# A change to a kernel

A Trainium2 kernel in raw Bass. Each change is traced through the code before it is run; then its result is given, and at the end why.

## The reference

~~~python
import numpy as np
import jax
import jax.numpy as jnp
def _softmax(x, axis=-1):
    return jax.nn.softmax(x, axis=axis)
def _gelu(x):
    return jax.nn.gelu(x, approximate=True)
def _silu(x):
    return jax.nn.silu(x)
def _sigmoid(x):
    return jax.nn.sigmoid(x)
def _layernorm(x, axis=-1, eps=1e-5):
    m = jnp.mean(x, axis=axis, keepdims=True)
    v = jnp.var(x, axis=axis, keepdims=True)
    return (x - m) / jnp.sqrt(v + eps)
def _scatter_add(tgt, idx, src, axis=0):
    return tgt.at[idx].add(src)
def _segment_sum(src, seg, n):
    return jax.ops.segment_sum(src, seg, n)
kernel_name = 'mk_conv_seq_d1_conv_nhwc768_1cf10e'
def setup_inputs(seed: int = 0):
    np.random.seed(seed)
    _w = jnp.asarray
    def _rec_inputs():
        import jax
        import jax.numpy as jnp
        _gk = jax.random.key(seed)
        x = -4.65e-05 + 0.9999 * jax.random.normal(jax.random.fold_in(_gk, 1), (1, 256, 256, 768), jnp.float32)
        return x
    x = _rec_inputs()
    def _L0_conv_setup():
        import jax, jax.numpy as jnp
        import numpy as np
        SPARSITY_THRESHOLD = 0.01
        HARD_THRESH_FRAC = 1.0
        def softshrink(x, lam):
            return jnp.where(x > lam, x - lam, jnp.where(x < -lam, x + lam, jnp.zeros_like(x)))
        def compl_mul_add_act(a, b, c):
            tmp = jnp.einsum('bxykis,kiot->stbxyko', a, b)
            real = tmp[0, 0] - tmp[1, 1]
            imag = tmp[1, 0] + tmp[0, 1]
            return jnp.stack([real, imag], axis=-1) + c
        key = jax.random.key(seed)
        k = jax.random.split(key, 5)
        B, H, W, C = (1, 256, 256, 768)
        nb, bs, factor = (8, 96, 1)
        scale = 0.02
        return {'x': jax.random.normal(k[0], (B, H, W, C), dtype=jnp.float32), 'w1': scale * jax.random.normal(k[1], (nb, bs, bs * factor, 2), dtype=jnp.float32), 'b1': scale * jax.random.normal(k[2], (nb, bs * factor, 2), dtype=jnp.float32), 'w2': scale * jax.random.normal(k[3], (nb, bs * factor, bs, 2), dtype=jnp.float32), 'b2': scale * jax.random.normal(k[4], (nb, bs, 2), dtype=jnp.float32)}
    _L0_conv_all = _L0_conv_setup()
    _L0_conv_in = {k: v for k, v in _L0_conv_all.items() if k in ('w1', 'b1', 'w2', 'b2', )}
    del _L0_conv_all
    return {
        "x": x,
        "L0_conv_w1": _L0_conv_in["w1"],
        "L0_conv_b1": _L0_conv_in["b1"],
        "L0_conv_w2": _L0_conv_in["w2"],
        "L0_conv_b2": _L0_conv_in["b2"],
    }
def reference(x, L0_conv_w1, L0_conv_b1, L0_conv_w2, L0_conv_b2):
    import jax
    import jax.numpy as jnp
    def _L0_conv_ref(x, w1, b1, w2, b2):
        import jax, jax.numpy as jnp
        import numpy as np
        SPARSITY_THRESHOLD = 0.01
        HARD_THRESH_FRAC = 1.0
        def softshrink(x, lam):
            return jnp.where(x > lam, x - lam, jnp.where(x < -lam, x + lam, jnp.zeros_like(x)))
        def compl_mul_add_act(a, b, c):
            tmp = jnp.einsum('bxykis,kiot->stbxyko', a, b)
            real = tmp[0, 0] - tmp[1, 1]
            imag = tmp[1, 0] + tmp[0, 1]
            return jnp.stack([real, imag], axis=-1) + c
        bias = x
        dtype = x.dtype
        B, H, W, C = x.shape
        nb, bs = (w1.shape[0], w1.shape[1])
        total_modes = H // 2 + 1
        kept_modes = int(total_modes * HARD_THRESH_FRAC)
        lo = total_modes - kept_modes
        hi = min(total_modes + kept_modes, H)
        xf = jnp.fft.rfft2(x.astype(jnp.float32), axes=(1, 2), norm='ortho')
        xf = xf.reshape(B, H, W // 2 + 1, nb, bs)
        xs = jnp.stack([xf.real, xf.imag], axis=-1)
        sub = xs[:, lo:hi, :kept_modes]
        o1 = jax.nn.relu(compl_mul_add_act(sub, w1, b1))
        o2 = jnp.zeros_like(xs).at[:, lo:hi, :kept_modes].set(compl_mul_add_act(o1, w2, b2))
        o2 = softshrink(o2, SPARSITY_THRESHOLD)
        xc = (o2[..., 0] + 1j * o2[..., 1]).reshape(B, H, W // 2 + 1, C)
        out = jnp.fft.irfft2(xc, s=(H, W), axes=(1, 2), norm='ortho').astype(dtype)
        return out + bias
    def _gn(v, G=32, eps=1e-5):
        B_, H_, W_, C_ = v.shape
        g = v.reshape(B_, H_, W_, G, C_ // G)
        m = jnp.mean(g, axis=(1, 2, 4), keepdims=True)
        s = jnp.var(g, axis=(1, 2, 4), keepdims=True)
        return ((g - m) / jnp.sqrt(s + eps)).reshape(v.shape)
    def _ln_c(v, eps=1e-6):
        m = jnp.mean(v, axis=-1, keepdims=True)
        s = jnp.var(v, axis=-1, keepdims=True)
        return (v - m) / jnp.sqrt(s + eps)
    def _ln_t(v, eps=1e-5):
        m = jnp.mean(v, axis=-1, keepdims=True)
        s = jnp.var(v, axis=-1, keepdims=True)
        return (v - m) / jnp.sqrt(s + eps)
    def _to_tokens(v):
        B_, H_, W_, C_ = v.shape
        return v.reshape(B_, H_ * W_, C_)
    def _from_tokens(t, like):
        return t.reshape(like.shape)
    x = _L0_conv_ref(x, L0_conv_w1, L0_conv_b1, L0_conv_w2, L0_conv_b2)
    return x
_drawn_inputs = setup_inputs
def setup_inputs(seed=0):
    import zlib
    import numpy as np
    out = dict(_drawn_inputs(seed))
    spreads = {}
    factors = {'L0_conv_b1': 8.0}
    for name, (base, spread) in spreads.items():
        noise = np.random.default_rng([zlib.crc32(name.encode()), seed]).standard_normal(out[name].shape)
        drawn = base * np.exp(spread * noise) if base else spread * noise
        out[name] = jnp.asarray(drawn.astype(out[name].dtype))
    for name, factor in factors.items():
        out[name] = (out[name] * factor).astype(out[name].dtype)
    return out
~~~

## The kernel

This version passes the check below. Parts that the changes do not touch are left out, as marked.

~~~python
from contextlib import ExitStack
import numpy as np
import concourse.bass as bass
from concourse import mybir
ALU = mybir.AluOpType
ACT = mybir.ActivationFunctionType
F32 = mybir.dt.float32
F32R = mybir.dt.float32r
LAMBDA = float(np.float32(0.01))
SIDE = 256
HALF = SIDE // 2
CHANNELS = 768
BLOCK = 96
NBLOCKS = CHANNELS // BLOCK
GROUPS = 4
GC = CHANNELS // GROUPS
PAIR = 2 * GC
KX = HALF + 1
UNITS = GROUPS * KX
STEPS = 2 * UNITS
QUAD = HALF // 2
WUNITS = GROUPS * QUAD
PITCH = HALF * PAIR + 1024
LEAD = 2
LAG = 6
DMA = 16
LOOP_FROM, LOOPS = 12, 27
SP_FROM, SP_LOOPS = 14, 26
class Index:
    def __init__(self, first, reg=None, stride=0):
        self.first, self.reg, self.stride, self.slot = first, reg, stride, first % 2
    def count(self, times=1, plus=0):
        value = times * self.first + plus
        return value if self.reg is None else self.reg * (times * self.stride) + value
    def uses(self, plus, dmas):
        value = dmas * DMA * (self.first // 2 + plus)
        return value if self.reg is None else self.reg * (dmas * DMA * self.stride // 2) + value
    def __add__(self, n):
        return Index(self.first + n, self.reg, self.stride)
    def __sub__(self, n):
        return self + -n
def group_of(unit):
    return unit // KX
def forward_at(g, u, b, reg):
    pos = 2 * u + b + 4 * LEAD
    if g < GROUPS - 1 and pos // 4 < QUAD + LEAD:
        return Index(QUAD * (g + 1) + pos // 4, reg, 2), pos % 4
    return None, 0
def inverse_at(g, u, b, reg):
    pos = 2 * (u - LAG) + b
    if g >= 1 and pos >= 0:
        return Index(QUAD * (g - 1) + pos // 4, reg, 2), pos % 4
    pos += 2 * KX
    if g >= 2 and pos < 4 * QUAD:
        return Index(QUAD * (g - 2) + pos // 4, reg, 2), pos % 4
    return None, 0
def walk(engine, unit, loop_from=LOOP_FROM, loops=LOOPS):
    for g in range(GROUPS):
        last = KX if g < GROUPS - 1 else (4 * QUAD) // 2 + LAG
        for u in range(loop_from):
            unit(g, u, None)
        with engine.Fori(0, loops) as r:
            for u in range(loop_from, loop_from + 4):
                unit(g, u, r)
        for u in range(loop_from + 4 * loops, last):
            unit(g, u, None)
def walk_w(engine, unit, first, start, end, last):
    for k in range(first, start):
        unit(Index(k))
    with engine.Fori(0, (end - start) // 2) as r:
        for k in range(start, start + 2):
            unit(Index(k, r, 2))
    for k in range(end, last):
        unit(Index(k))
def spectral_conv(nc, x, w1, b1, w2, b2, fwd_w, inv_w, fwd_h, inv_h, out):
    s1 = nc.dram_tensor("s1_scratch", (GROUPS, 2, HALF, PITCH), F32, kind="Internal").ap()
    s2 = nc.dram_tensor("s2_scratch", (GROUPS, 2, HALF, PITCH), F32, kind="Internal").ap()
    with ExitStack() as ctx:
        def sb(name, shape, dt=F32):
            return ctx.enter_context(nc.sbuf_tensor(name, shape, dt))
        def ps(name):
            return ctx.enter_context(nc.psum_tensor(name, [128, 512], F32))
        def sem(name):
            return ctx.enter_context(nc.semaphore(name))
# ... lines 85 to 87 left out
        wmov = sb("wmov", [128, 2, 2, 2, PAIR])
        wout = sb("wout", [128, 2, 2, 2, PAIR])
        vmov = sb("vmov", [128, 2, 2, 2, PAIR])
        xr = sb("xr", [128, 2, 2, 2, 2, GC])
        vev = sb("vev", [128, 2, PAIR])
        vw = sb("vw", [128, 2, 2, PAIR])
        vp = sb("vp", [128, 2, 2, 2, GC])
        yt = sb("yt", [128, 2, 2, 2, 2, GC])
# ... lines 96 to 102 left out
        above = sb("above", [128, 2, 2, 2 * BLOCK])
        shrunk = sb("shrunk", [128, 2, 2, 2 * BLOCK])
        shr_hi = sb("shr_hi", [128, 2, 2, 2, 2 * BLOCK], F32R)
        shr_lo = sb("shr_lo", [128, 2, 2, 2, 2 * BLOCK], F32R)
        sout = sb("sout", [128, 2, 2, 2, GC])
        fw = sb("fw", [128, 2, 128])
        iw = sb("iw", [128, 2, 2, 128])
        fh = sb("fh", [128, 2, 2, 4, 128], F32R)
        ih = sb("ih", [128, 2, 2, 128], F32R)
        m1 = sb("m1", [BLOCK + 1, 2, NBLOCKS, 3, BLOCK], F32R)
        m2 = sb("m2", [BLOCK + 1, 2, NBLOCKS, 3, BLOCK], F32R)
        minus2l = sb("minus2l", [128, 1])
        h_bank = [ps("h_bank0"), ps("h_bank1")]
        l1_bank, l2_bank = ps("l1_bank"), ps("l2_bank")
        ih_bank = [ps("ih_even"), ps("ih_odd")]
        fwd_bank, inv_bank = ps("fwd_bank"), ps("inv_bank")
        wconst_in, hconst_in, mlp_in = sem("wconst_in"), sem("hconst_in"), sem("mlp_in")
        prepared = sem("prepared")
        x_in = [sem("x_in0"), sem("x_in1")]
        hfold_done = [sem("hfold0_done"), sem("hfold1_done")]
        pfold_done = sem("pfold_done")
        wfold_done = sem("wfold_done")
        fwd_mm = sem("fwd_mm")
        fwd_out = sem("fwd_out")
# ... lines 127 to 133 left out
        above_done, shrunk_done = sem("above_done"), sem("shrunk_done")
        shr_hi_done, shr_lo_done = sem("shr_hi_done"), sem("shr_lo_done")
        ih_mm, ih_out = sem("ih_mm"), sem("ih_out")
# ... lines 137 to 142 left out
        vev_done = sem("vev_done")
        vw_done = sem("vw_done")
        vp_done = sem("vp_done")
        yt_rows = sem("yt_rows")
        yt_done = sem("yt_done")
        y_put = [sem("y_put0"), sem("y_put1")]
# ... lines 149 to 151 left out
        def tile_of(scratch, g, t, q):
            return scratch[g, t, q, 0:HALF * PAIR].rearrange("(h c) -> h c", h=HALF)
        def slots_of(scratch, g, t, row):
            return scratch[g, t].rearrange("(o k) c -> k o c", o=2)[:, :, bass.ts(row, PAIR)]
        def local(k):
            return k.count(1, -QUAD * (k.first // QUAD))
        def mirrored(k):
            if k.first % QUAD == 0:
                return HALF // 2
            value = HALF - k.first % QUAD
            return value if k.reg is None else k.reg * -k.stride + value
        def image(a, k, pair, hh):
            g = k.first // QUAD
            row = a[0, HALF * hh:HALF * (hh + 1)][mirrored(k) if pair else local(k)]
            return row.rearrange("(v w) c -> w v c", v=2)[:, :, g * GC:(g + 1) * GC]
        block = ctx.enter_context(nc.Block())
        @block.sync
        def _(sp):
            def load_rows(tile, k, landed):
                for pair in range(2):
                    for hh in range(2):
                        sp.dma_start(tile[:, k.slot, pair, hh], image(x, k, pair, hh)).then_inc(landed[k.slot], DMA)
            def store_s1(k):
                sp.wait_ge(fwd_out, k.count(4, 4))
                g = k.first // QUAD
                for t in range(2):
# ... lines 178 to 188 left out
            def fwd_unit(k):
                if k.first + 3 < WUNITS:
                    for pair in range(2):
                        sp.wait_ge(hfold_done[pair], k.count(1, 2))
                    load_rows(xt, k + 3, x_in)
                if 1 <= k.first < WUNITS + 1:
                    store_s1(k - 1)
            def load_sin(u):
                g = group_of(u.first)
                v = u.first - KX * g
                if v == 0:
                    for s in range(2):
                        sp.wait_ge(s1_put[s], 4 * DMA * QUAD // 2 * (g + 1))
                    sp.wait_ge(s1_edge, 2 * DMA * (g + 1))
                for t in range(2):
                    sp.dma_start(sin[:, u.slot, t], tile_of(s1, g, t, 0 if v < 2 else u.count(1, -1 - KX * g))) \
                        .then_inc(sin_in[u.slot], DMA)
            def store_s2(u):
# ... lines 207 to 209 left out
                if v >= 2:
                    for t in range(2):
                        sp.dma_start(tile_of(s2, g, t, u.count(1, -1 - KX * g)),
                                     sout[:, u.slot, t].rearrange("p e c -> p (e c)")).then_inc(s2_put[u.slot], DMA)
                    return
                re_at, im_at = tile_of(s2, g, v, 0), tile_of(s2, g, 1 - v, 0)
                sp.dma_start(re_at[0:64], sout[0:64, u.slot, 0].rearrange("p e c -> p (e c)")) \
                    .then_inc(s2_put[u.slot], DMA)
                sp.dma_start(im_at[65:128], sout[65:128, u.slot, 1].rearrange("p e c -> p (e c)")) \
                    .then_inc(s2_put[u.slot], DMA)
                sp.dma_start(re_at[64:65, 0:GC], sout[64:65, u.slot, 0, 0]).then_inc(s2_edge[u.slot], DMA)
                sp.dma_start(im_at[64:65, GC:], sout[64:65, u.slot, 1, 1]).then_inc(s2_edge[u.slot], DMA)
            def load_vmov(j):
                g = j.first // QUAD
                if j.first % QUAD == 0:
                    for s in range(2):
                        sp.wait_ge(s2_put[s], 2 * DMA * ((KX * (g + 1) + 1 - s) // 2))
                        sp.wait_ge(s2_edge[s], 2 * DMA * (g + 1))
                if j.first >= 2:
                    sp.wait_ge(inv_mm, j.count(4, -4))
                for t in range(2):
                    part = slice(64 * t, 64 * t + 64)
                    sp.dma_start(vmov[part, j.slot, 0], slots_of(s2, g, t, local(j))).then_inc(v_in[j.slot], DMA)
                    if j.first % QUAD:
                        sp.dma_start(vmov[part, j.slot, 1], slots_of(s2, g, 1 - t, local(j) + QUAD)) \
                            .then_inc(v_in[j.slot], DMA)
                    else:
                        sp.dma_start(vmov[part, j.slot, 1, :, 0:GC], slots_of(s2, g, t, QUAD)[:, :, 0:GC]) \
                            .then_inc(v_in[j.slot], DMA)
                        sp.dma_start(vmov[part, j.slot, 1, :, GC:], slots_of(s2, g, 1 - t, QUAD)[:, :, GC:]) \
                            .then_inc(v_edge, DMA)
            def store_y(j):
                sp.wait_ge(yt_done, j.count(1, 1))
                for pair in range(2):
                    for hh in range(2):
                        sp.dma_start(image(out, j, pair, hh), yt[:, j.slot, pair, hh]).then_inc(y_put[j.slot], DMA)
            def inv_unit(j):
                if (j.first + 1) % QUAD and j.first < WUNITS:
                    load_vmov(j + 1)
                if 1 <= j.first < WUNITS + 1:
                    if j.first >= 3:
                        sp.wait_ge(yt_done, j.count(1, -2))
                    load_rows(xr, j - 1, xr_in)
                if j.first >= 3:
                    store_y(j - 3)
            def unit(g, u, reg):
                at = Index(KX * g + u, reg, 4)
                if at.first + 2 < UNITS:
                    sp.wait_ge(sin_lo_done, at.count(2, 2))
                    load_sin(at + 2)
                if 4 <= at.first < UNITS + 4:
                    store_s2(at - 4)
                for b in range(2):
                    k, tile = forward_at(g, u, b, reg)
                    if k and tile == 0:
                        fwd_unit(k)
                    j, tile = inverse_at(g, u, b, reg)
                    if j and tile == 0:
                        inv_unit(j)
                if u == LAG - 1 and g >= 1:
                    load_vmov(Index(QUAD * (g - 1)))
            sp.dma_start(fw[:, :, :], fwd_w).then_inc(wconst_in, DMA)
            for k in range(2):
                load_rows(xt, Index(k), x_in)
# ... lines 274 to 281 left out
            sp.dma_start(raw_i[:, 0:512], inv_h).then_inc(hconst_in, DMA)
            sp.dma_start(iw[:, :, :, :], inv_w).then_inc(wconst_in, DMA)
            for pair in range(2):
                sp.wait_ge(hfold_done[pair], 1)
            load_rows(xt, Index(2), x_in)
            walk_w(sp, fwd_unit, 0, 2, QUAD - 4, QUAD + LEAD)
            sp.wait_ge(prepared, PREPARED)
            load_sin(Index(0))
            load_sin(Index(1))
            walk(sp, unit, SP_FROM, SP_LOOPS)
            first = WUNITS - QUAD
            load_vmov(Index(first))
            walk_w(sp, inv_unit, first, first + 4, WUNITS - 2, WUNITS + 3)
            for s in range(2):
                sp.wait_ge(y_put[s], 4 * DMA * WUNITS // 2)
        @block.tensor
        def _(pe):
            def forward_h(u, b):
                n = 2 * u.first + b
                if b == 0:
                    pe.wait_ge(sin_lo_done, u.count(2, 2))
                if n >= 2:
                    pe.wait_ge(spec_lo_done, u.count(2, b - 1))
                v = u.first - KX * group_of(u.first)
                plan = {0: ((0, 2), (1, 3)), 1: ((1, 2), (0, 3))}.get(v, ((0, 0), (1, 1)))
# ... lines 307 to 347 left out
            def inverse_h(u, b):
                v, e = (u - 2, 0) if b else (u - 3, 1)
                if e == 0:
                    pe.wait_ge(shr_lo_done, v.count(2, 2))
                if v.first >= 1:
                    pe.wait_ge(ih_out, v.count(2, e - 1))
                for p, (part, data) in enumerate(((0, shr_hi), (1, shr_hi), (0, shr_lo))):
                    mm = nc.tensor.matmul(ih_bank[e][:, 0:PAIR], ih[:, part, e], data[:, v.slot, e],
                                          start=p == 0, stop=p == 2)
                mm.then_inc(ih_mm, 1)
            def fwd_tile(k, tile):
                if tile == 0:
                    pe.wait_ge(wfold_done, k.count(2, 2))
                if 4 * k.first + tile >= 1:
                    pe.wait_ge(fwd_out, k.count(4, tile))
                nc.tensor.matmul(fwd_bank[:, 0:PAIR], fw[:, tile // 2], wmov[:, k.slot, tile // 2, tile % 2],
                                 start=True, stop=True).then_inc(fwd_mm, 1)
            def inv_tile(j, tile):
                form, o = tile // 2, tile % 2
                if tile == 0:
                    pe.wait_ge(v_in[j.slot], j.uses(1, 4))
                if o:
                    pe.wait_ge(vev_done, j.count(2, form + 1))
                elif 2 * j.first + form >= 1:
                    pe.wait_ge(vw_done, j.count(2, form))
                if form and j.first % QUAD == 0:
                    if o == 0:
                        pe.wait_ge(v_edge, 2 * DMA * (j.first // QUAD + 1))
                    nc.tensor.matmul(inv_bank[:, 0:GC], iw[:, 0, o], vmov[:, j.slot, 1, o, 0:GC],
                                     start=True, stop=True)
                    nc.tensor.matmul(inv_bank[:, GC:PAIR], iw[:, 1, o], vmov[:, j.slot, 1, o, GC:],
                                     start=True, stop=True).then_inc(inv_mm, 1)
                else:
                    nc.tensor.matmul(inv_bank[:, 0:PAIR], iw[:, form, o], vmov[:, j.slot, form, o],
                                     start=True, stop=True).then_inc(inv_mm, 1)
            def unit(g, u, reg):
                at = Index(KX * g + u, reg, 4)
                for b in range(2):
                    n = 2 * at.first + b
                    if n < STEPS:
                        forward_h(at, b)
                    if 1 <= n < STEPS + 1:
                        layer1(at, b)
                    if 5 <= n < STEPS + 5:
                        inverse_h(at, b)
                    k, tile = forward_at(g, u, b, reg)
                    if k and k.first < WUNITS:
                        fwd_tile(k, tile)
                    j, tile = inverse_at(g, u, b, reg)
                    if j:
                        inv_tile(j, tile)
                    if 2 <= n < STEPS + 2:
                        layer2(at, b)
            def fwd_alone(k):
                for tile in range(4):
                    fwd_tile(k, tile)
            def inv_alone(j):
                for tile in range(4):
                    inv_tile(j, tile)
            pe.wait_ge(wconst_in, 2 * DMA)
            walk_w(pe, fwd_alone, 0, 2, QUAD, QUAD + LEAD)
            pe.wait_ge(prepared, PREPARED)
            walk(pe, unit)
            first = WUNITS - QUAD
            walk_w(pe, inv_alone, first, first + 2, WUNITS, WUNITS)
        @block.scalar
        def _(act):
            def fwd_out_tile(k, tile):
                act.wait_ge(fwd_mm, k.count(4, tile + 1))
                if tile == 0 and k.first >= 2:
                    act.wait_ge(s1_put[k.slot], k.uses(0, 4))
                    if k.first % QUAD == 2:
                        act.wait_ge(s1_edge, 2 * DMA * (k.first // QUAD + 1))
                nc.scalar.activation(wout[:, k.slot, tile // 2, tile % 2], fwd_bank[:, 0:PAIR],
                                     ACT.Copy).then_inc(fwd_out, 1)
            def inv_even(j, form):
                act.wait_ge(inv_mm, j.count(4, 2 * form + 1))
                if j.first >= 1:
                    act.wait_ge(vw_done, j.count(2, form - 1))
                nc.scalar.activation(vev[:, form], inv_bank[:, 0:PAIR], ACT.Copy).then_inc(vev_done, 1)
            def split_sin(u, t):
                if t == 0:
                    act.wait_ge(sin_in[u.slot], u.uses(1, 2))
                    if u.first >= 2:
                        act.wait_ge(h_mm, u.count(2, -2))
                nc.scalar.activation(sin_hi[:, u.slot, t], sin[:, u.slot, t], ACT.Copy).then_inc(sin_hi_done, 1)
            def step(u, b):
                n = 2 * u.first + b
                if 3 <= n < STEPS + 3:
                    act.wait_ge(l2_mm, u.count(2, b - 2))
                    if n >= 5:
                        act.wait_ge(shrunk_done, u.count(2, b - 4))
                    nc.scalar.activation(above[:, (n - 3) % 2].rearrange("p e c -> p (e c)"),
                                         l2_bank[:, 0:PAIR], ACT.Relu, bias=minus2l[:, 0:1]).then_inc(above_done, 1)
                if n < STEPS:
                    act.wait_ge(h_mm, u.count(2, b + 1))
                    if n >= 2:
                        act.wait_ge(l1_mm, u.count(2, b - 1))
                    nc.scalar.activation(spec_hi[0:BLOCK, n % 2].rearrange("p t y -> p (t y)"),
                                         h_bank[b][0:BLOCK, :], ACT.Copy).then_inc(spec_hi_done, 1)
                if 6 <= n < STEPS + 6:
                    v = u - 3
                    act.wait_ge(ih_mm, v.count(2, b + 1))
                    if b == 0 and v.first >= 2:
                        act.wait_ge(s2_put[v.slot], v.uses(0, 2))
                        g = group_of(v.first)
                        if 2 <= v.first - KX * g < 4:
                            act.wait_ge(s2_edge[v.slot], 2 * DMA * (g + 1))
                    nc.scalar.activation(sout[:, v.slot, :, b].rearrange("p t (k c) -> p k t c", k=2),
                                         ih_bank[b][:, 0:PAIR].rearrange("p (k t c) -> p k t c", k=2, t=2),
                                         ACT.Copy).then_inc(ih_out, 1)
                if 3 <= n < STEPS + 3:
                    act.wait_ge(shrunk_done, u.count(2, b - 2))
                    v, blk = (u - 1, 0) if b else (u - 2, 1)
                    if blk == 0 and v.first >= 2:
                        act.wait_ge(ih_mm, v.count(2, -2))
                    nc.scalar.activation(shr_hi[:, v.slot, :, blk], shrunk[:, (n - 3) % 2],
                                         ACT.Copy).then_inc(shr_hi_done, 1)
                if 1 <= n < STEPS + 1:
                    act.wait_ge(l1_mm, u.count(2, b))
                    if n >= 3:
                        act.wait_ge(l2_mm, u.count(2, b - 2))
                    nc.scalar.activation(hid_hi[0:BLOCK, (n - 1) % 2].rearrange("p t y -> p (t y)"),
                                         l1_bank[0:BLOCK, :], ACT.Relu).then_inc(hid_hi_done, 1)
                if u.first + 1 < UNITS:
                    split_sin(u + 1, b)
            def unit(g, u, reg):
                for b in range(2):
                    step(Index(KX * g + u, reg, 4), b)
                    k, tile = forward_at(g, u, b, reg)
                    if k and k.first < WUNITS:
                        fwd_out_tile(k, tile)
                    j, tile = inverse_at(g, u, b, reg)
                    if j and tile % 2 == 0:
                        inv_even(j, tile // 2)
            def fwd_alone(k):
                for tile in range(4):
                    fwd_out_tile(k, tile)
            def inv_alone(j):
                for form in range(2):
                    inv_even(j, form)
            walk_w(act, fwd_alone, 0, 4, QUAD, QUAD + LEAD)
            act.wait_ge(prepared, PREPARED)
            for t in range(2):
                split_sin(Index(0), t)
            walk(act, unit)
            first = WUNITS - QUAD
            walk_w(act, inv_alone, first, first + 2, WUNITS, WUNITS)
        def fold_h(eng, vec, k, pair):
            eng.wait_ge(x_in[k.slot], k.uses(1, 4))
            if k.first >= 1:
                eng.wait_ge(pfold_done, k.count(1, 0))
            vec.tensor_tensor(hf[:, pair, 0], xt[:, k.slot, pair, 0], xt[:, k.slot, pair, 1], ALU.add)
            vec.tensor_tensor(hf[:, pair, 1], xt[:, k.slot, pair, 0], xt[:, k.slot, pair, 1],
                              ALU.subtract).then_inc(hfold_done[pair], 1)
        def fold_p(eng, vec, k):
            for pair in range(2):
                eng.wait_ge(hfold_done[pair], k.count(1, 1))
            if k.first >= 1:
                eng.wait_ge(wfold_done, k.count(2, 0))
# ... lines 508 to 517 left out
        def _(dve):
            steps = [0]
            def prep(instruction):
                steps[0] += 1
                instruction.then_inc(prepared, 1)
                dve.wait_ge(prepared, steps[0])
# ... lines 524 to 556 left out
            def fwd_step(k, tile):
                if tile % 2 and k.first + 1 < WUNITS:
                    fold_w(k + 1, tile // 2)
            def split_sin(u, t):
                dve.wait_ge(sin_hi_done, u.count(2, t + 1))
                nc.vector.tensor_tensor(sin_lo[:, u.slot, t], sin[:, u.slot, t], sin_hi[:, u.slot, t].bitcast(F32),
                                        ALU.subtract).then_inc(sin_lo_done, 1)
            def step(u, b):
                n = 2 * u.first + b
                if 3 <= n < STEPS + 3:
                    s = (n - 3) % 2
                    dve.wait_ge(above_done, u.count(2, b - 2))
                    if n >= 5:
                        dve.wait_ge(shr_lo_done, u.count(2, b - 4))
                    nc.vector.scalar_tensor_tensor(shrunk[:, s].rearrange("p e c -> p (e c)"), l2_bank[:, 0:PAIR],
                                                   0.0, above[:, s].rearrange("p e c -> p (e c)"),
                                                   ALU.min, ALU.add).then_inc(shrunk_done, 1)
                if n < STEPS:
                    dve.wait_ge(spec_hi_done, u.count(2, b + 1))
                    nc.vector.tensor_tensor(spec_lo[:, n % 2].rearrange("p t y -> p (t y)"), h_bank[b][0:BLOCK, :],
                                            spec_hi[0:BLOCK, n % 2].rearrange("p t y -> p (t y)").bitcast(F32),
                                            ALU.subtract).then_inc(spec_lo_done, 1)
                if 3 <= n < STEPS + 3:
                    dve.wait_ge(shr_hi_done, u.count(2, b - 2))
                    v, blk = (u - 1, 0) if b else (u - 2, 1)
                    nc.vector.tensor_tensor(shr_lo[:, v.slot, :, blk], shrunk[:, (n - 3) % 2],
                                            shr_hi[:, v.slot, :, blk].bitcast(F32),
                                            ALU.subtract).then_inc(shr_lo_done, 1)
                if u.first + 1 < UNITS:
                    split_sin(u + 1, b)
                if 1 <= n < STEPS + 1:
                    s = (n - 1) % 2
                    dve.wait_ge(hid_hi_done, u.count(2, b))
                    nc.vector.scalar_tensor_tensor(hid_lo[:, s].rearrange("p t y -> p (t y)"), l1_bank[0:BLOCK, :], 0.0,
                                                   hid_hi[0:BLOCK, s].rearrange("p t y -> p (t y)").bitcast(F32),
                                                   ALU.max, ALU.subtract).then_inc(hid_lo_done, 1)
            def unfold_w(j, form):
                dve.wait_ge(vev_done, j.count(2, form + 1))
                dve.wait_ge(inv_mm, j.count(4, 2 * form + 2))
                if form == 0 and j.first >= 1:
                    dve.wait_ge(vp_done, j.count(1, 0))
                nc.vector.tensor_tensor(vw[:, form, 0], vev[:, form], inv_bank[:, 0:PAIR], ALU.add)
                nc.vector.tensor_tensor(vw[:, form, 1], vev[:, form], inv_bank[:, 0:PAIR],
                                        ALU.subtract).then_inc(vw_done, 1)
            def unfold_h(j):
                dve.wait_ge(vp_done, j.count(1, 1))
                if j.first >= 2:
                    dve.wait_ge(y_put[j.slot], j.uses(0, 4))
                for hh in range(2):
                    nc.vector.tensor_tensor(yt[:, j.slot, :, hh], vp[:, :, :, 0], vp[:, :, :, 1],
                                            ALU.subtract if hh else ALU.add).then_inc(yt_rows, 1)
            def add_x(j):
                dve.wait_ge(yt_rows, j.count(2, 2))
                dve.wait_ge(xr_in[j.slot], j.uses(1, 4))
                rows = yt[:, j.slot].rearrange("p a h v c -> p (a h v c)")
                nc.vector.tensor_tensor(rows, rows, xr[:, j.slot].rearrange("p a h v c -> p (a h v c)"),
                                        ALU.add).then_inc(yt_done, 1)
            def inv_step(j, tile):
                if tile % 2 and j.first < WUNITS:
                    unfold_w(j, tile // 2)
                if tile == 2 and 1 <= j.first < WUNITS + 1:
                    unfold_h(j - 1)
                if tile == 0 and j.first >= 2:
                    add_x(j - 2)
            def unit(g, u, reg):
                for b in range(2):
                    step(Index(KX * g + u, reg, 4), b)
                    k, tile = forward_at(g, u, b, reg)
                    if k:
                        fwd_step(k, tile)
                    j, tile = inverse_at(g, u, b, reg)
                    if j:
                        inv_step(j, tile)
            def fwd_alone(k):
                for tile in range(4):
                    fwd_step(k, tile)
                    if tile == 0:
                        fold_h(dve, nc.vector, k + 2, 1)
                fold_p(dve, nc.vector, k + 2)
            def inv_alone(j):
                for tile in range(4):
                    inv_step(j, tile)
# ... lines 639 to 643 left out
            fold_p(dve, nc.vector, Index(1))
            prepare()
            walk_w(dve, fwd_alone, 0, 2, QUAD - 2, QUAD + LEAD)
            for t in range(2):
                split_sin(Index(0), t)
            walk(dve, unit)
            first = WUNITS - QUAD
            walk_w(dve, inv_alone, first, first + 2, WUNITS, WUNITS + 2)
        @block.gpsimd
        def _(pool):
            def unfold_p(j):
                pool.wait_ge(vw_done, j.count(2, 2))
                if j.first >= 1:
                    pool.wait_ge(yt_rows, j.count(2, 0))
                if j.first % QUAD == 0:
                    for pair in range(2):
                        last = nc.gpsimd.tensor_copy(vp[:, pair].rearrange("p v e c -> p (v e c)"),
                                                     vw[:, pair].rearrange("p v c -> p (v c)"))
                else:
                    c, s = (vw[:, form].rearrange("p v (e c) -> p v e c", e=2) for form in range(2))
                    nc.gpsimd.tensor_tensor(vp[:, 0].rearrange("p v e c -> p (v e c)"),
                                            vw[:, 0].rearrange("p v c -> p (v c)"),
                                            vw[:, 1].rearrange("p v c -> p (v c)"), ALU.add)
                    nc.gpsimd.tensor_tensor(vp[:, 1, :, 0], c[:, :, 0], s[:, :, 0], ALU.subtract)
                    last = nc.gpsimd.tensor_tensor(vp[:, 1, :, 1], s[:, :, 1], c[:, :, 1], ALU.subtract)
                last.then_inc(vp_done, 1)
            def unit(g, u, reg):
                for b in range(2):
                    k, tile = forward_at(g, u, b, reg)
                    if k and tile == 0 and k.first + 2 < WUNITS:
                        for pair in range(2):
                            fold_h(pool, nc.gpsimd, k + 2, pair)
                        fold_p(pool, nc.gpsimd, k + 2)
                    j, tile = inverse_at(g, u, b, reg)
                    if j and tile == 3:
                        unfold_p(j)
            walk_w(pool, lambda k: fold_h(pool, nc.gpsimd, k, 0), 0, 2, QUAD + LEAD, QUAD + LEAD + 2)
            walk(pool, unit)
            first = WUNITS - QUAD
            walk_w(pool, unfold_p, first, first + 2, WUNITS, WUNITS)
PREPARED = 27
def dft_constants():
    def twelve(v):
        m, e = np.frexp(v)
        return np.ldexp(np.rint(m * 4096.0) / 4096.0, e)
    def parts(a):
        hi = twelve(a)
        return np.ascontiguousarray(np.stack([hi, twelve(a - hi)], axis=1).astype(np.float32))
    i = np.arange(HALF)
    scale = 1.0 / np.sqrt(SIDE)
    fwd_w, inv_w = np.zeros((HALF, 2, 128)), np.zeros((128, 2, 2, HALF))
    fwd_h, inv_h = np.zeros((128, 2, 4, HALF)), np.zeros((HALF, 2, 128))
    row = np.arange(128)
    for parity in range(2):
        angle = 2 * np.pi * (np.outer(i, 2 * i + parity) % SIDE) / SIDE
        cos, sin = scale * np.cos(angle), scale * np.sin(angle)
        k = QUAD
        fwd_w[:, parity, :k], fwd_w[:, parity, k:] = cos[:, :k], -sin[:, :k]
        inv_w[:k, 0, parity], inv_w[k:, 0, parity] = 2 * cos[:, :k].T, -2 * sin[:, :k].T
        at = np.where(row > 64, row - 64, row)
        is_cos = (row < 64) | ((row == 64) & (parity == 0))
        c, s = cos[at] * is_cos[:, None], sin[at] * ~is_cos[:, None]
        fwd_h[:, parity, 0], fwd_h[:, parity, 1], fwd_h[:, parity, 2], fwd_h[:, parity, 3] = c + s, c - s, c, -s
        inv_h[:, parity] = (c + s).T
    nyquist = scale * (1.0 - 2.0 * (i % 2))
    fwd_w[:, 0, 64] = nyquist
    inv_w[0, 0, 0], inv_w[64, 0, 0] = scale, nyquist
    inv_w[:, 1] = inv_w[:, 0]
    inv_w[0:64, 1] *= -1.0
    inv_w[64, 1, 0] *= -1.0
    fwd_h, inv_h = parts(fwd_h), parts(inv_h)
    return (fwd_w.astype(np.float32), inv_w.astype(np.float32),
            fwd_h.reshape(128, 2, -1), inv_h.reshape(128, -1))
def kernel(**inputs):
# ... lines 718 to 724 left out
    args = [nc.dram_tensor("in_" + name, a.shape, mybir.dt.from_np(a.dtype), kind="ExternalInput").ap()
            for name, a in arrays.items()]
    out = nc.dram_tensor("out_dram", arrays["x"].shape, F32, kind="ExternalOutput").ap()
# ... lines 728 to 731 left out
~~~

## The check

Each version is built for the chip and then run in the instruction-level simulator with its race detector on. The run must end, and the outputs must be finite and agree with the reference within bounds. A version can fail by a data race, a semaphore race, a deadlock, NaN or inf, wrong values, a read of memory that it has not written, or a refusal by the build. The simulator fills memory that was never written with NaN and refuses most reads of bytes that still belong to an earlier tile.

## Change 1, to the kernel above

~~~diff
--- before.py
+++ after.py
@@ -24,8 +24,10 @@
 LEAD = 2
 LAG = 6
 DMA = 16
-LOOP_FROM, LOOPS = 12, 27
-SP_FROM, SP_LOOPS = 14, 26
+SPAN = 8
+LOOP_FROM, LOOPS = 12, 13
+SP_FROM, SP_LOOPS = 16, 13
+ALONE = WUNITS - QUAD
 class Index:
     def __init__(self, first, reg=None, stride=0):
         self.first, self.reg, self.stride, self.slot = first, reg, stride, first % 2
@@ -44,15 +46,15 @@
 def forward_at(g, u, b, reg):
     pos = 2 * u + b + 4 * LEAD
     if g < GROUPS - 1 and pos // 4 < QUAD + LEAD:
-        return Index(QUAD * (g + 1) + pos // 4, reg, 2), pos % 4
+        return Index(QUAD * (g + 1) + pos // 4, reg, SPAN // 2), pos % 4
     return None, 0
 def inverse_at(g, u, b, reg):
     pos = 2 * (u - LAG) + b
     if g >= 1 and pos >= 0:
-        return Index(QUAD * (g - 1) + pos // 4, reg, 2), pos % 4
+        return Index(QUAD * (g - 1) + pos // 4, reg, SPAN // 2), pos % 4
     pos += 2 * KX
     if g >= 2 and pos < 4 * QUAD:
-        return Index(QUAD * (g - 2) + pos // 4, reg, 2), pos % 4
+        return Index(QUAD * (g - 2) + pos // 4, reg, SPAN // 2), pos % 4
     return None, 0
 def walk(engine, unit, loop_from=LOOP_FROM, loops=LOOPS):
     for g in range(GROUPS):
@@ -60,9 +62,9 @@
         for u in range(loop_from):
             unit(g, u, None)
         with engine.Fori(0, loops) as r:
-            for u in range(loop_from, loop_from + 4):
+            for u in range(loop_from, loop_from + SPAN):
                 unit(g, u, r)
-        for u in range(loop_from + 4 * loops, last):
+        for u in range(loop_from + SPAN * loops, last):
             unit(g, u, None)
 def walk_w(engine, unit, first, start, end, last):
     for k in range(first, start):
@@ -115,7 +117,7 @@
         h_bank = [ps("h_bank0"), ps("h_bank1")]
         l1_bank, l2_bank = ps("l1_bank"), ps("l2_bank")
         ih_bank = [ps("ih_even"), ps("ih_odd")]
-        fwd_bank, inv_bank = ps("fwd_bank"), ps("inv_bank")
+        fwd_beside, inv_beside = ps("fwd_bank"), ps("inv_bank")
         wconst_in, hconst_in, mlp_in = sem("wconst_in"), sem("hconst_in"), sem("mlp_in")
         prepared = sem("prepared")
         x_in = [sem("x_in0"), sem("x_in1")]
@@ -160,6 +162,23 @@
                 return HALF // 2
             value = HALF - k.first % QUAD
             return value if k.reg is None else k.reg * -k.stride + value
+        def fwd_bank(k, tile):
+            return fwd_beside if k.first >= QUAD + LEAD else [fwd_beside, inv_beside, *h_bank][tile]
+        def inv_bank(j, tile):
+            if j.first < ALONE:
+                return inv_beside
+            return [[inv_beside, fwd_beside, *h_bank], [l1_bank, l2_bank, *ih_bank]][j.slot][tile]
+        def vw_of(j):
+            if j.first >= ALONE and j.slot:
+                return [part[:, :, :, :].rearrange("p v e c -> p (v e c)") for part in (above, shrunk)]
+            return [vw[:, form].rearrange("p v c -> p (v c)") for form in range(2)]
+        def vp_of(j):
+            return sout[:, :, :, :, :] if j.first >= ALONE and j.slot else vp[:, :, :, :, :]
+        def store_y(queue, j):
+            queue.wait_ge(yt_done, j.count(1, 1))
+            for pair in range(2):
+                for hh in range(2):
+                    queue.dma_start(image(out, j, pair, hh), yt[:, j.slot, pair, hh]).then_inc(y_put[j.slot], DMA)
         def image(a, k, pair, hh):
             g = k.first // QUAD
             row = a[0, HALF * hh:HALF * (hh + 1)][mirrored(k) if pair else local(k)]
@@ -227,7 +246,7 @@
                         sp.wait_ge(s2_edge[s], 2 * DMA * (g + 1))
                 if j.first >= 2:
                     sp.wait_ge(inv_mm, j.count(4, -4))
-                for t in range(2):
+                for t in (1, 0):
                     part = slice(64 * t, 64 * t + 64)
                     sp.dma_start(vmov[part, j.slot, 0], slots_of(s2, g, t, local(j))).then_inc(v_in[j.slot], DMA)
                     if j.first % QUAD:
@@ -238,11 +257,6 @@
                             .then_inc(v_in[j.slot], DMA)
                         sp.dma_start(vmov[part, j.slot, 1, :, GC:], slots_of(s2, g, 1 - t, QUAD)[:, :, GC:]) \
                             .then_inc(v_edge, DMA)
-            def store_y(j):
-                sp.wait_ge(yt_done, j.count(1, 1))
-                for pair in range(2):
-                    for hh in range(2):
-                        sp.dma_start(image(out, j, pair, hh), yt[:, j.slot, pair, hh]).then_inc(y_put[j.slot], DMA)
             def inv_unit(j):
                 if (j.first + 1) % QUAD and j.first < WUNITS:
                     load_vmov(j + 1)
@@ -250,10 +264,10 @@
                     if j.first >= 3:
                         sp.wait_ge(yt_done, j.count(1, -2))
                     load_rows(xr, j - 1, xr_in)
-                if j.first >= 3:
-                    store_y(j - 3)
+                if 3 <= j.first < ALONE:
+                    store_y(sp, j - 3)
             def unit(g, u, reg):
-                at = Index(KX * g + u, reg, 4)
+                at = Index(KX * g + u, reg, SPAN)
                 if at.first + 2 < UNITS:
                     sp.wait_ge(sin_lo_done, at.count(2, 2))
                     load_sin(at + 2)
@@ -289,9 +303,8 @@
             load_sin(Index(0))
             load_sin(Index(1))
             walk(sp, unit, SP_FROM, SP_LOOPS)
-            first = WUNITS - QUAD
-            load_vmov(Index(first))
-            walk_w(sp, inv_unit, first, first + 4, WUNITS - 2, WUNITS + 3)
+            load_vmov(Index(ALONE))
+            walk_w(sp, inv_unit, ALONE, ALONE + 2, WUNITS - 2, WUNITS + 1)
             for s in range(2):
                 sp.wait_ge(y_put[s], 4 * DMA * WUNITS // 2)
         @block.tensor
@@ -358,30 +371,36 @@
             def fwd_tile(k, tile):
                 if tile == 0:
                     pe.wait_ge(wfold_done, k.count(2, 2))
-                if 4 * k.first + tile >= 1:
+                if k.first >= QUAD + LEAD:
                     pe.wait_ge(fwd_out, k.count(4, tile))
-                nc.tensor.matmul(fwd_bank[:, 0:PAIR], fw[:, tile // 2], wmov[:, k.slot, tile // 2, tile % 2],
+                elif k.first >= 1:
+                    pe.wait_ge(fwd_out, k.count(4, tile - 3))
+                nc.tensor.matmul(fwd_bank(k, tile)[:, 0:PAIR], fw[:, tile // 2], wmov[:, k.slot, tile // 2, tile % 2],
                                  start=True, stop=True).then_inc(fwd_mm, 1)
             def inv_tile(j, tile):
                 form, o = tile // 2, tile % 2
+                bank = inv_bank(j, tile)
                 if tile == 0:
                     pe.wait_ge(v_in[j.slot], j.uses(1, 4))
-                if o:
+                if j.first >= ALONE:
+                    if j.first >= ALONE + 2:
+                        pe.wait_ge(vw_done if o else vev_done, j.count(2, form - 3))
+                elif o:
                     pe.wait_ge(vev_done, j.count(2, form + 1))
                 elif 2 * j.first + form >= 1:
                     pe.wait_ge(vw_done, j.count(2, form))
                 if form and j.first % QUAD == 0:
                     if o == 0:
                         pe.wait_ge(v_edge, 2 * DMA * (j.first // QUAD + 1))
-                    nc.tensor.matmul(inv_bank[:, 0:GC], iw[:, 0, o], vmov[:, j.slot, 1, o, 0:GC],
+                    nc.tensor.matmul(bank[:, 0:GC], iw[:, 0, o], vmov[:, j.slot, 1, o, 0:GC],
                                      start=True, stop=True)
-                    nc.tensor.matmul(inv_bank[:, GC:PAIR], iw[:, 1, o], vmov[:, j.slot, 1, o, GC:],
+                    nc.tensor.matmul(bank[:, GC:PAIR], iw[:, 1, o], vmov[:, j.slot, 1, o, GC:],
                                      start=True, stop=True).then_inc(inv_mm, 1)
                 else:
-                    nc.tensor.matmul(inv_bank[:, 0:PAIR], iw[:, form, o], vmov[:, j.slot, form, o],
+                    nc.tensor.matmul(bank[:, 0:PAIR], iw[:, form, o], vmov[:, j.slot, form, o],
                                      start=True, stop=True).then_inc(inv_mm, 1)
             def unit(g, u, reg):
-                at = Index(KX * g + u, reg, 4)
+                at = Index(KX * g + u, reg, SPAN)
                 for b in range(2):
                     n = 2 * at.first + b
                     if n < STEPS:
@@ -407,9 +426,13 @@
             pe.wait_ge(wconst_in, 2 * DMA)
             walk_w(pe, fwd_alone, 0, 2, QUAD, QUAD + LEAD)
             pe.wait_ge(prepared, PREPARED)
+            pe.wait_ge(fwd_out, 4 * (QUAD + LEAD))
             walk(pe, unit)
-            first = WUNITS - QUAD
-            walk_w(pe, inv_alone, first, first + 2, WUNITS, WUNITS)
+            pe.wait_ge(vw_done, 2 * ALONE)
+            pe.wait_ge(fwd_out, 4 * WUNITS)
+            pe.wait_ge(shrunk_done, STEPS)
+            pe.wait_ge(ih_out, STEPS)
+            walk_w(pe, inv_alone, ALONE, ALONE + 2, WUNITS, WUNITS)
         @block.scalar
         def _(act):
             def fwd_out_tile(k, tile):
@@ -418,13 +441,13 @@
                     act.wait_ge(s1_put[k.slot], k.uses(0, 4))
                     if k.first % QUAD == 2:
                         act.wait_ge(s1_edge, 2 * DMA * (k.first // QUAD + 1))
-                nc.scalar.activation(wout[:, k.slot, tile // 2, tile % 2], fwd_bank[:, 0:PAIR],
+                nc.scalar.activation(wout[:, k.slot, tile // 2, tile % 2], fwd_bank(k, tile)[:, 0:PAIR],
                                      ACT.Copy).then_inc(fwd_out, 1)
             def inv_even(j, form):
                 act.wait_ge(inv_mm, j.count(4, 2 * form + 1))
                 if j.first >= 1:
                     act.wait_ge(vw_done, j.count(2, form - 1))
-                nc.scalar.activation(vev[:, form], inv_bank[:, 0:PAIR], ACT.Copy).then_inc(vev_done, 1)
+                nc.scalar.activation(vev[:, form], inv_bank(j, 2 * form)[:, 0:PAIR], ACT.Copy).then_inc(vev_done, 1)
             def split_sin(u, t):
                 if t == 0:
                     act.wait_ge(sin_in[u.slot], u.uses(1, 2))
@@ -473,7 +496,7 @@
                     split_sin(u + 1, b)
             def unit(g, u, reg):
                 for b in range(2):
-                    step(Index(KX * g + u, reg, 4), b)
+                    step(Index(KX * g + u, reg, SPAN), b)
                     k, tile = forward_at(g, u, b, reg)
                     if k and k.first < WUNITS:
                         fwd_out_tile(k, tile)
@@ -484,15 +507,17 @@
                 for tile in range(4):
                     fwd_out_tile(k, tile)
             def inv_alone(j):
-                for form in range(2):
-                    inv_even(j, form)
+                if j.first < WUNITS:
+                    for form in range(2):
+                        inv_even(j, form)
+                store_y(act, j - 2)
             walk_w(act, fwd_alone, 0, 4, QUAD, QUAD + LEAD)
             act.wait_ge(prepared, PREPARED)
             for t in range(2):
                 split_sin(Index(0), t)
             walk(act, unit)
-            first = WUNITS - QUAD
-            walk_w(act, inv_alone, first, first + 2, WUNITS, WUNITS)
+            store_y(act, Index(ALONE - 3))
+            walk_w(act, inv_alone, ALONE, ALONE + 2, WUNITS, WUNITS + 2)
         def fold_h(eng, vec, k, pair):
             eng.wait_ge(x_in[k.slot], k.uses(1, 4))
             if k.first >= 1:
@@ -594,16 +619,17 @@
                 dve.wait_ge(vev_done, j.count(2, form + 1))
                 dve.wait_ge(inv_mm, j.count(4, 2 * form + 2))
                 if form == 0 and j.first >= 1:
-                    dve.wait_ge(vp_done, j.count(1, 0))
-                nc.vector.tensor_tensor(vw[:, form, 0], vev[:, form], inv_bank[:, 0:PAIR], ALU.add)
-                nc.vector.tensor_tensor(vw[:, form, 1], vev[:, form], inv_bank[:, 0:PAIR],
+                    dve.wait_ge(vp_done, j.count(1, 0 if j.first <= ALONE else -1))
+                odd, to = inv_bank(j, 2 * form + 1), vw_of(j)[form]
+                nc.vector.tensor_tensor(to[:, 0:PAIR], vev[:, form], odd[:, 0:PAIR], ALU.add)
+                nc.vector.tensor_tensor(to[:, PAIR:], vev[:, form], odd[:, 0:PAIR],
                                         ALU.subtract).then_inc(vw_done, 1)
             def unfold_h(j):
                 dve.wait_ge(vp_done, j.count(1, 1))
                 if j.first >= 2:
                     dve.wait_ge(y_put[j.slot], j.uses(0, 4))
                 for hh in range(2):
-                    nc.vector.tensor_tensor(yt[:, j.slot, :, hh], vp[:, :, :, 0], vp[:, :, :, 1],
+                    nc.vector.tensor_tensor(yt[:, j.slot, :, hh], vp_of(j)[:, :, :, 0], vp_of(j)[:, :, :, 1],
                                             ALU.subtract if hh else ALU.add).then_inc(yt_rows, 1)
             def add_x(j):
                 dve.wait_ge(yt_rows, j.count(2, 2))
@@ -620,7 +646,7 @@
                     add_x(j - 2)
             def unit(g, u, reg):
                 for b in range(2):
-                    step(Index(KX * g + u, reg, 4), b)
+                    step(Index(KX * g + u, reg, SPAN), b)
                     k, tile = forward_at(g, u, b, reg)
                     if k:
                         fwd_step(k, tile)
@@ -647,25 +673,22 @@
             for t in range(2):
                 split_sin(Index(0), t)
             walk(dve, unit)
-            first = WUNITS - QUAD
-            walk_w(dve, inv_alone, first, first + 2, WUNITS, WUNITS + 2)
+            walk_w(dve, inv_alone, ALONE, ALONE + 2, WUNITS, WUNITS + 2)
         @block.gpsimd
         def _(pool):
             def unfold_p(j):
                 pool.wait_ge(vw_done, j.count(2, 2))
                 if j.first >= 1:
-                    pool.wait_ge(yt_rows, j.count(2, 0))
+                    pool.wait_ge(yt_rows, j.count(2, 0 if j.first <= ALONE else -2))
+                source, to = vw_of(j), vp_of(j)
                 if j.first % QUAD == 0:
                     for pair in range(2):
-                        last = nc.gpsimd.tensor_copy(vp[:, pair].rearrange("p v e c -> p (v e c)"),
-                                                     vw[:, pair].rearrange("p v c -> p (v c)"))
+                        last = nc.gpsimd.tensor_copy(to[:, pair].rearrange("p v e c -> p (v e c)"), source[pair])
                 else:
-                    c, s = (vw[:, form].rearrange("p v (e c) -> p v e c", e=2) for form in range(2))
-                    nc.gpsimd.tensor_tensor(vp[:, 0].rearrange("p v e c -> p (v e c)"),
-                                            vw[:, 0].rearrange("p v c -> p (v c)"),
-                                            vw[:, 1].rearrange("p v c -> p (v c)"), ALU.add)
-                    nc.gpsimd.tensor_tensor(vp[:, 1, :, 0], c[:, :, 0], s[:, :, 0], ALU.subtract)
-                    last = nc.gpsimd.tensor_tensor(vp[:, 1, :, 1], s[:, :, 1], c[:, :, 1], ALU.subtract)
+                    c, s = (part.rearrange("p (v e c) -> p v e c", v=2, e=2) for part in source)
+                    nc.gpsimd.tensor_tensor(to[:, 0].rearrange("p v e c -> p (v e c)"), *source, ALU.add)
+                    nc.gpsimd.tensor_tensor(to[:, 1, :, 0], c[:, :, 0], s[:, :, 0], ALU.subtract)
+                    last = nc.gpsimd.tensor_tensor(to[:, 1, :, 1], s[:, :, 1], c[:, :, 1], ALU.subtract)
                 last.then_inc(vp_done, 1)
             def unit(g, u, reg):
                 for b in range(2):
@@ -679,8 +702,7 @@
                         unfold_p(j)
             walk_w(pool, lambda k: fold_h(pool, nc.gpsimd, k, 0), 0, 2, QUAD + LEAD, QUAD + LEAD + 2)
             walk(pool, unit)
-            first = WUNITS - QUAD
-            walk_w(pool, unfold_p, first, first + 2, WUNITS, WUNITS)
+            walk_w(pool, unfold_p, ALONE, ALONE + 2, WUNITS, WUNITS)
 PREPARED = 27
 def dft_constants():
     def twelve(v):
~~~

### Trace

1. The diff, hunk by hunk.
 - Constants: `SPAN = 8`, loops `12, 13`, SP loops `16, 13`, `ALONE` = 256-64 = 192.
 - `forward_at`, `inverse_at`: register stride becomes 4. `walk`: 8 units per trip.
 - PSUM: `fwd_beside`, `inv_beside`, with selector functions that also lend `h_bank`, `l1_bank`, `l2_bank`, `ih_bank`.
 - `vw_of`, `vp_of`: odd units from 192 use `above`/`shrunk` and `sout`.
 - `store_y` takes a queue. SP stores unit j - 3 for j below `ALONE`; ACT stores the rest (`y_put`, `yt_done`).
 - `load_vmov`: order of `t` reversed.
 - SP tail `walk_w` becomes `ALONE + 2` .. `WUNITS + 1`.
 - PE: waits of `fwd_tile` and `inv_tile`, plus new waits before and after `walk`.
 - ACT, DVE, Pool: banks, `SPAN`, and the one-unit-deeper waits on `vp_done` and `yt_rows`.

2. Loop coverage. Non-SP engines: u 0..11 unrolled, 12..115 in the loop, 116 up to 129 (134 for g = 3) unrolled. SP: 0..15, 16..119, then 120 on. Each u is met once. Eight units advance pos by 16, so k advances by 4 = `SPAN // 2`. Stride 8 and stride 4 are even, so `slot` stays fixed. `uses` with stride 4 gives dmas*16*2 per trip, which is two uses of a slot per trip: right.

3. Inside a loop every Python test looks at `first` only, so no derived unit whose group a test or division takes from `first` may cross a group within a trip range. Non-SP: forward pos at u = 12..19 is 32..47, k local 8..11, last trip +48 gives 59. Pool uses k+2 = 61, DVE k+1 = 60. No crossing. Inverse: pos 12..27, j local 3..6, last 54. No crossing either.

4. SP's `at`: `load_sin(at + 2)` has v from 18 to 25, last trip 121 < 129. `store_s2(at - 4)` has v 12 to 19, last 115. Inverse with tile 0: u = 16 gives pos 20, j 5; the last is u = 22, j 8, plus 48 = 56; `load_vmov(j + 1)` reaches 57. These hold.

5. SP's forward side. Tile 0 requires pos % 4 == 0 with pos = 2u+b+8: u = 16, 18, 20, 22 give pos 40, 44, 48, 52 and k local 10, 11, 12, 13. `fwd_unit` does `load_rows(xt, k + 3, x_in)`. Question: does k+3 stay below 64? First trip: 13+3 = 16. Middle trip r = 6: 16+24 = 40. Last trip r = 12: 16+48 = 64. That is the next group's unit 0. In the earlier version SP looped u = 14..117, so u = 118 was unrolled and the largest looped value was k = 60, k+3 = 63. Now u = 118 = 16+96+6 is inside the loop.

6. What that load addresses, for g = 0. `k + 3` is `Index(64+16, r, 4)`. `image` takes `g = k.first // QUAD` = 80//64 = 1, so channels 192:384. `local(k)` is r*4 + 80-64 = 64 at r = 12. The absolute unit is 128, whose image should be group 2, channels 384:576, row 0. `mirrored` gives 128-16-48 = 64, which equals the special value for unit 0, but with group 1's channels. So all four DMAs bring the wrong channels, and the pair 0 ones the wrong rows (64 and 192 in place of 0 and 128).

7. Is it reloaded later? The unrolled u = 120 gives pos 248, k = 62 local, k+3 = 65, which is unit 129. Unit 128 is loaded only by that one trip; the initial loads are units 0, 1, 2 and the SP `walk_w` serves the first group. The Pool fold of unit 128 waits `x_in[0]` for its count, which the wrong load meets. The data is finite and in bounds (row 64 of 128), so no race, hang or NaN comes from it. Group 1 repeats this for unit 192, feeding group 3. The folded input of units 128 and 192 is wrong, so four image rows of half the channels enter the forward transform with foreign data, and the spectra of groups 2 and 3 change everywhere.

8. For g = 2 the guard `k.first + 3 < WUNITS` sees 192+16 = 208, so a load of unit 256 is issued at r = 12. It goes to `xt` slot 0 after `hfold_done` reaches 255, so unit 254 is already folded and nobody reads the slot later. Addresses: group 3, row 64, in bounds. Harmless.

9. New bank sharing. Prologue on PE: tile t of k waits `fwd_out >= 4k+t-3`, which is exactly the same tile of k-1 evacuated. `pe.wait_ge(fwd_out, 4 * (QUAD + LEAD))` = 264 frees `h_bank` before `walk`. `prepare` is left out, so its use of banks is not judged. Tail: `vw_done` 384, `fwd_out` 1024, `shrunk_done` STEPS and `ih_out` STEPS cover the readers of all borrowed banks; the last `l1_bank` and `h_bank` readers precede the last `shrunk` step in DVE order. For j >= 194, `vev_done >= 2j+form-3` is unit j-2's same form. Closed.

10. Borrowed SBUF. `above` holds 2*2*192 = 768 floats, equal to 2*`PAIR`; `sout` has vp's shape. The first write to `sout` is Pool's unit 193, downstream of `load_vmov(Index(ALONE))`, which waits for all `s2_put` and `s2_edge`. `vp_done >= j-1` for j = 194 is 193, so unit 192 has been consumed. `yt_rows >= 2j-2` for 194 is 386, so unit 192's vp has been read. ACT's last read of `shrunk` is ordered by `shr_hi_done`, which DVE waited for.

11. Stores and deadlock. SP stores 0..188, ACT stores 189, then j-2 for j = 192..257, ending at 255. `unfold_h(191)` needs y of 189, which ACT queues before its tail. `unfold_h(192)` needs y of 190, issued after `inv_even(192, 1)`, which needs `inv_mm` 771 and `vw_done` 384. `add_x(j - 2)` comes at tile 0, ahead of what ACT waits for. SP's tail loop has j-1 from 193, inside the group, and peels at 254. No cycle.

12. Forecast. The certain fault on every schedule is step 6: SP's last loop trip loads unit 128 (and 192) from the previous group's channels. Everything stays finite and ordered. The residual `x` dominates the output, so the error is diluted: about 1/64 of the rows feeding the spectral branch are foreign, although the altered rows are fully wrong in that branch. The kernel's hi/lo operand splits suggest fine accuracy is expected, so a comparison with the reference should expose it.

Verdict before the run: it gives wrong values (chance of passing: 7 in 100).

### Result

The version produced NaN or inf.

~~~text
output 0 (1, 256, 256, 768): relative error nan (under 2e-2 is asked for); farthest at (0, 68, 0, 576): nan for 0.02423727884888649; 2949120 of 50331648 elements are not finite
~~~

## Trying a fix

The message counts 2949120 = 60 * 256 * 192 elements, first at row 68, channel 576: group 3. The new `store_y(act, j - 2)` runs in a loop whose first index is 194, hence `Index(192, r, 2)`. `mirrored` tests `k.first % QUAD == 0` and returns 64 on every trip. Pair 1 of units 194, 196, ..., 252 therefore goes to rows 64 and 192. Rows 68, 70, ..., 126 and these plus 128 stay unwritten: 60 rows. The loop must begin after unit 192's store, so four units are peeled; `mirrored` is right for a constant first index. The same slip, a derived index leaving its group inside a loop, is step 6's `load_rows(xt, k + 3, x_in)` at `u = 118`; `SP_FROM` 14 ends that loop at 117.

~~~diff
--- before.py
+++ after.py
@@ -27,5 +27,5 @@
 SPAN = 8
 LOOP_FROM, LOOPS = 12, 13
-SP_FROM, SP_LOOPS = 16, 13
+SP_FROM, SP_LOOPS = 14, 13
 ALONE = WUNITS - QUAD
 class Index:
@@ -518,5 +518,5 @@
             walk(act, unit)
             store_y(act, Index(ALONE - 3))
-            walk_w(act, inv_alone, ALONE, ALONE + 2, WUNITS, WUNITS + 2)
+            walk_w(act, inv_alone, ALONE, ALONE + 4, WUNITS, WUNITS + 2)
         def fold_h(eng, vec, k, pair):
             eng.wait_ge(x_in[k.slot], k.uses(1, 4))
~~~

The ACT loop then stores units 194 to 253, all inside group 3 with a nonzero first remainder, so every mirrored row is written once. SP loops over 14 to 117, the range of the passing kernel, and its largest looped load is local unit 63. Instruction order and semaphore counts stay as they were, except that the stray load of unit 256 disappears. The left-out SP lines and a numeric fault hidden by the NaN are the remaining risk, a small one. Chance of passing: 90 in 100.

The patched version passed the check.

The pass confirms that with the ACT loop beginning at 196 every row of group 3 is stored finitely, in the simulator; the patched version was not run on a chip. The patch cures the addressing without adding order, and gives up only two looped ACT units, now unrolled, and SP's start at 16. The `SP_FROM` hunk was not tested alone, so the run does not prove it; the code's arithmetic supports it. The two slips are not quite the same, as the text before the run had it: the looped store index runs from 192 to 252 and never leaves group 3, but starts on the multiple of `QUAD` that `mirrored` treats apart, while only the load's index leaves its group.

## Why change 1 failed

Two rules decide the case, both from the kernel's code. A Python test on `k.first` is made once, when the loop body is emitted, so its answer holds on every trip. `mirrored` may therefore be looped only from an index that is not a multiple of `QUAD`. The kernel before the change looped SP's `store_y(j - 3)` from `first + 4`, so from unit 193.

The second fault falls under the same reading: `image` takes `g = k.first // QUAD` once, so a looped index has to stay in its group through the last trip. The earlier SP loop ended at u = 117, which kept `k + 3` inside.

By the code's arithmetic a chip would miss the same rows; only the NaN fill belongs to the simulator.

The trace in hindsight. Step 11 took "j-2 for j = 192..257, ending at 255" as a list of completed stores. It checked queue order and deadlock but never put `j - 2` through `image` inside the ACT loop. Step 3 had stated that Python tests see `first` only, and step 6 even named `mirrored`'s special value. Evaluating `mirrored(Index(192, r, 2))` would have shown 64 on every trip.

Steps 5 to 7 recount correctly, and the patched version mends those loads too. Step 12's "Everything stays finite" was false. The NaN hid what the foreign channels alone do against the bound, a relative error under 2e-2 on an output that step 12 itself called dominated by `x`, and the patched version removed both faults together.

To carry over. When a looped call gains an offset or its loop's range moves, evaluate each Python test or division on `first` (here `% QUAD == 0` and `// QUAD` in the address helpers) for the shifted index, and check that its answer is right through the last trip, because the answer found when the body is emitted holds on every trip.
